# A change to a kernel

A Trainium2 kernel in raw Bass. Each change is traced through the code before it is run; then its result is given, and at the end why.

## The inputs

From the reference program:

~~~python
kernel_name = 'mk_xattn_ffn_d4_seqx_r8_e3e9dd'
~~~

The reference program's inputs, by name, type and shape:

~~~text
x: float32 [8, 256, 128]
ctx_1024: float32 [8, 256, 128]
fside_1x1xSxS2_0: float32 [1, 1, 256, 256]
mask_1x1xSxS2_ik0: int32 [1, 1, 256, 256]
mask_1x1xSxS2_fk0: float32 [1, 1, 256, 256]
mask_1x1xSxS2_ik1: int32 [1, 1, 256, 256]
L0_xattn_wq_w: float32 [128, 128]
L0_xattn_wq_b: float32 [128]
L0_xattn_wk_w: float32 [128, 128]
L0_xattn_wk_b: float32 [128]
L0_xattn_wv_w: float32 [128, 128]
L0_xattn_wv_b: float32 [128]
L0_xattn_out_w: float32 [128, 128]
L0_xattn_out_b: float32 [128]
L0_ffn_gate_w: float32 [128, 8]
L0_ffn_Wg: float32 [8, 128, 256]
L0_ffn_Wu: float32 [8, 128, 256]
L0_ffn_Wd: float32 [8, 256, 128]
L1_xattn_wq: float32 [128, 16, 8]
L1_xattn_wk: float32 [128, 16, 8]
L1_xattn_wv: float32 [128, 16, 8]
L1_xattn_wo: float32 [16, 8, 128]
L1_ffn_w_ln1: float32 [128]
L1_ffn_Wq: float32 [128, 1024]
L1_ffn_Wkva: float32 [128, 48]
L1_ffn_Wkvb: float32 [16, 512]
L1_ffn_Wo: float32 [1024, 128]
L1_ffn_w_ln2: float32 [128]
L1_ffn_Wgate: float32 [128, 8]
L1_ffn_expert_bias: float32 [8]
L1_ffn_Wg: float32 [8, 128, 64]
L1_ffn_Wu: float32 [8, 128, 64]
L1_ffn_Wd: float32 [8, 64, 128]
L1_ffn_sWg: float32 [1, 128, 64]
L1_ffn_sWu: float32 [1, 128, 64]
L1_ffn_sWd: float32 [1, 64, 128]
L2_xattn_Wq: float32 [128, 128]
L2_xattn_bq: float32 [128]
L2_xattn_Wk: float32 [128, 128]
L2_xattn_bk: float32 [128]
L2_xattn_Wv: float32 [128, 128]
L2_xattn_bv: float32 [128]
L2_xattn_Wo: float32 [128, 128]
L2_xattn_bo: float32 [128]
L2_ffn_Wr: float32 [128, 16]
L2_ffn_br: float32 [16]
L2_ffn_W1: float32 [16, 128, 512]
L2_ffn_W3: float32 [16, 128, 512]
L2_ffn_W2: float32 [16, 512, 128]
L2_ffn_gamma: float32 [16, 128]
L2_ffn_beta: float32 [16, 128]
L3_xattn_wq_w: float32 [128, 128]
L3_xattn_wq_b: float32 [128]
L3_xattn_wk_w: float32 [128, 128]
L3_xattn_wk_b: float32 [128]
L3_xattn_wv_w: float32 [128, 128]
L3_xattn_wv_b: float32 [128]
L3_xattn_wo_w: float32 [128, 128]
L3_xattn_wo_b: float32 [128]
L3_ffn_w_gate: float32 [384, 128]
L3_ffn_w_up: float32 [384, 128]
L3_ffn_w_down: float32 [128, 384]
~~~

## The kernel

This version passes the check below. Parts that the changes do not touch are left out, as marked.

~~~python
from contextlib import ExitStack, nullcontext
import concourse.bass as bass
from concourse import mybir
P = 128
D = 128
B, S = 8, 256
NT = B * S // P
PAIR = 2 * S
NPAIR = B // 2
TP = PAIR // P
H, HD = 16, 8
G = 4
HG = H // G
VW = HD + 1
EPS = 1e-5
# ... lines 16 to 23 left out
N_CHOSEN = 512 // 8 * 2
class Parts:
    pass
N_CONST = 4
ATTN_SEMS = """ln_partial ln_stats ln_msq pool_vare rstd_ready xn_ready xn_turned xnt_ready ctx_copied k_projected q_projected
# ... lines 29 to 35 stand in the diff
    SC, PT, PV, MI = c.SC, c.PT, c.PV, c.MI
    scale = 1.0 if kind == "alibi" else HD ** -0.5
    DUOS = H
    PER_B = DUOS // 2
    VD = 32 if mla else HD
    SLOT = 64 if mla else 32
    OT_H = P // SLOT
# ... lines 43 to 49 stand in the diff
        T_BLOCKS = ((0, 0), (0, 1), (1, 0), (1, 1))
    KEYS = (P, S) if mla else (S, S)
    def ot_of_step(st):
        u = st - 2
# ... lines 54 to 75 stand in the diff
        s = stage_sems(nc, scope, name, ATTN_SEMS)
        scope.callback(clear_sems, nc, s)
# ... lines 78 to 93 stand in the diff
        A.pt = sb("pt", [P, 2, 2, 4, P])
        A.ot = sb("ot", [P, S])
        A.rec = sb("rec", [P, 2, OT_H])
        A.attn = sb("attn", [P, 2, 2, H * VD])
        A.attnt = sb("attnt", [P, NA, P])
        A.m01 = sb("m01", [P, 2, S]) if kind in ("alibi", "mul") else None
        A.alibi = sb("alibi", [P, 2, S], BF16) if kind == "alibi" else None
        A.maskt_f = sb("maskt_f", [P, 2, S]) if kind == "alibi" else None
        A.open_k = sb("open_k", [P, S]) if kind == "alibi" else None
        A.open_q = sb("open_q", [P, 2, S]) if kind == "alibi" else None
        A.ctx = None if mla else sb("ctx", [P, PAIR])
# ... lines 105 to 111 stand in the diff
            nc.gpsimd.memset(A.v[:, :, :, :], 1.0).then_inc(s["qbd_zeroed"], 1)
            nc.gpsimd.memset(A.qbd[:, :, :], 0.0).then_inc(s["qbd_zeroed"], 1)
# ... lines 114 to 135 stand in the diff
                            rows = slice(64 * i, 64 * i + 64)
                            ins_ = nc.gpsimd.tensor_tensor(A.qbd[rows, 2 * t + i, :], A.rot[rows, t % 2, 0, :],
                                                           A.rot[rows, t % 2, 1, :], ALU.add)
                        ins_.then_inc(s["q_ready"], 1)
        @block.tensor
        def _(pe):
            pe.wait_ge(W.loaded, W.n_loaded)
            if kind == "alibi":
# ... lines 144 to 184 stand in the diff
                                pe.wait_ge(s["v_ready"], n * TP + t)
                            nc.tensor.matmul(PV[:, :], A.latent[:, t * P:(t + 1) * P], W.wvb[:, :], start=True, stop=True)\
                                .then_inc(s["v_projected"], 1)
                    pe.wait_ge(s["rope_rotated"], (n + 1) * 2)
                    for t in range(PER_B):
                        if t >= 2:
                            pe.wait_ge(s["k_ready"], n * PER_B + t - 1)
                        nc.tensor.matmul(PT[:, t % 2, :], W.wkb[:, t, :], A.latent[:, :], start=True, stop=True)\
                            .then_inc(s["k_projected"], 1)
                    pe.wait_ge(s["q_ready"], n * PER_B + PER_B)
                    pe.wait_ge(s["k_ready"], n * PER_B + PER_B)
# ... lines 196 to 201 stand in the diff
                        h, bank = hh + i, u % 2 * 2 + i
                        for qt in range(2):
                            q0 = b * S + qt * P
                            out = SC[:, bank, qt * S:qt * S + KEYS[qt]]
                            ins_ = nc.tensor.matmul(out, A.qbd[:, h, q0:q0 + P],
                                                    A.kt[:, h // 2 if mla else h // HG, b * S:b * S + KEYS[qt]],
                                                    start=True, stop=kind != "alibi")
                            if kind == "alibi":
                                ins_ = nc.tensor.matmul(out, c.slope_ident[:, h, :], A.alibi[:, qt, :], start=False, stop=True)
                    ins_.then_inc(s["scores_ready"], 1)
# ... lines 212 to 229 stand in the diff
                            h = hh + i
                            r0 = SLOT * (h % OT_H)
                            q0 = P if mla and kt == 1 else 0
                            src = A.pt[:, u % 2, i, 2 * kt:2 * kt + (S - q0) // P, :].rearrange("p b q -> p (b q)")
# ... lines 234 to 252 stand in the diff
                        ins_ = nc.tensor.matmul(MI[:, 0:D], A.attnt[:, a, :], W.wo[:, a, :], start=a == 0, stop=mla and a == NA - 1)
# ... lines 254 to 278 stand in the diff
            if kind in ("alibi", "mul"):
                nc.vector.tensor_scalar(A.m01[:, :, :], W.mask_i[:, :, :], 0.0, None, ALU.not_equal).then_inc(s["setup"], 1)
            if kind == "alibi":
                nc.vector.tensor_scalar(A.maskt_f[:, :, :], W.maskt_i[:, :, :], 0.0, None, ALU.not_equal).then_inc(s["setup"], 1)
                dve.wait_ge(s["setup"], 2)
                nc.vector.tensor_tensor(W.bias[:, :, :], W.bias[:, :, :], A.m01[:, :, :], ALU.mult).then_inc(s["setup"], 1)
                nc.vector.tensor_tensor(A.open_k[:, :], A.maskt_f[:, 0, :], A.maskt_f[:, 1, :], ALU.add).then_inc(s["setup"], 1)
                nc.vector.tensor_scalar(A.m01[:, :, :], A.m01[:, :, :], 1.0, BIG, ALU.subtract, ALU.mult).then_inc(s["setup"], 1)
                dve.wait_ge(s["setup"], 5)
                nc.vector.tensor_tensor(A.alibi[:, :, :], W.bias[:, :, :], A.m01[:, :, :], ALU.add).then_inc(s["setup"], 1)
                dve.wait_ge(s["open_counted"], 1)
                for b in range(2):
                    nc.vector.tensor_scalar(A.open_q[:, b, :], MI[:, 0:S], 0.0, None, ALU.is_gt).then_inc(s["setup"], 1)
# ... lines 292 to 333 stand in the diff
                            dst, src = A.qbd[rows, g * HG + j, :], SC[rows, g, :]
                            if kind == "alibi":
                                ins_ = nc.vector.scalar_tensor_tensor(dst, src, W.bq[rows, g:g + 1],
                                                                      A.open_q[rows, :, :].rearrange("p b s -> p (b s)"),
                                                                      ALU.add, ALU.mult)
                            else:
                                ins_ = nc.vector.tensor_scalar(dst, src, W.bq[rows, g:g + 1], scale, ALU.add, ALU.mult)
                        ins_.then_inc(s["q_ready"], 1)
                def rotate():
                    dve.wait_ge(s["rope_projected"], n + 1)
                    for k in range(2):
                        nc.vector.tensor_tensor(A.rot[:, 0, k, :], PT[:, k, :], W.rope_k[:, k, :], ALU.mult).then_inc(s["rope_rotated"], 1)
                    dve.wait_ge(s["rope_rotated"], (n + 1) * 2)
                    nc.vector.tensor_tensor(A.rope[:, :], A.rot[:, 0, 0, :], A.rot[:, 0, 1, :], ALU.add).then_inc(s["rope_ready"], 1)
                    dve.wait_ge(s["rope_ready"], n + 1)
                    for t in range(PER_B):
                        dve.wait_ge(s["q_projected"], n * PER_B + t + 1)
                        if t >= 2:
                            dve.wait_ge(s["q_ready"], n * PER_B + t - 1)
                        for k in range(2):
                            nc.vector.tensor_tensor(A.rot[:, t % 2, k, :], SC[:, t % 2 * 2 + k, :], W.rope_q[:, k, :], ALU.mult)\
                                .then_inc(s["q_rotated"], 1)
                    for t in range(PER_B):
                        dve.wait_ge(s["k_projected"], n * PER_B + t + 1)
                        nc.vector.tensor_tensor(A.kt[:, t, :], PT[:, t % 2, :], A.rope[:, :], ALU.add).then_inc(s["k_ready"], 1)
                def mask_and_max(u):
                    dve.wait_ge(s["scores_ready"], n * DUOS + u + 1)
# ... lines 361 to 364 left out
                    else:
                        if u >= 2:
                            dve.wait_ge(s["p_ready"], n * DUOS + u - 1)
# ... lines 368 to 374 left out
                                    ALU.mult if kind == "mul" else ALU.add, ALU.max, A.mx[:, u % 2, i, qt:qt + 1])
                        ins_.then_inc(s["masked"], 1)
                    dve.wait_ge(s["masked"], n * DUOS + u + 1)
                    if kind == "alibi" and u >= 2:
# ... lines 379 to 392 stand in the diff
                    nc.vector.reciprocal(A.rec[:, :, :], pv[:, :, :, VD]).then_inc(s["sum_inverted"], 1)
                    dve.wait_ge(s["sum_inverted"], n * OTS + o + 1)
                    for qt in range(2):
                        ins_ = nc.vector.tensor_tensor(
                            A.attn[:, b, qt, h0 * VD:(h0 + OT_H) * VD].rearrange("p (h w) -> p h w", h=OT_H),
                            pv[:, qt, :, 0:VD], A.rec[:, qt, :].unsqueeze(2).to_broadcast([P, OT_H, VD]), ALU.mult)
# ... lines 399 to 439 stand in the diff
                    if u >= 2:
                        act.wait_ge(s["p_turned"], (n * DUOS + u - 1) * 2)
                    for i in range(2):
                        for qt in range(2):
                            keys = KEYS[qt]
                            src = (SC[:, u % 2 * 2 + i, qt * S:qt * S + keys] if kind == "alibi"
# ... lines 446 to 461 stand in the diff
                    else:
                        for j in range(OT_H):
# ... lines 464 to 483 stand in the diff
    with nc.Block() as block:
        @block.gpsimd
        def _(pool):
            for one in s.values():
# ... lines 488 to 490 left out
def gate_tokens(nc, name, c, s, A, kind, src, w_gate, w_col, E, loaded, n_loaded, bias_row=None, keep_rows=None):
    N_IT = NT // TP
    with nc.Block() as block:
        @block.gpsimd
        def _(pool):
            with loop(pool, N_IT) as it:
                pool.wait_ge(s["stats"], it * TP + TP)
                pool.nop(nofuse=True)
                if kind == "rms":
                    nc.gpsimd.tensor_tensor(A.msq[:, :], A.mv[:, :, 0], A.mv[:, :, 0], ALU.mult).then_inc(s["msq"], 1)
                    pool.wait_ge(s["msq"], it + 1)
                    nc.gpsimd.tensor_tensor(A.vare[:, :], A.msq[:, :], A.mv[:, :, 1], ALU.add).then_inc(s["vare"], 1)
                    pool.wait_ge(s["vare"], it * 2 + 1)
                    pool.nop(nofuse=True)
                    nc.gpsimd.tensor_scalar(A.vare[:, :], A.vare[:, :], EPS, None, ALU.add).then_inc(s["vare"], 1)
                    pool.wait_ge(s["vare"], it * 2 + 2)
                else:
                    nc.gpsimd.tensor_scalar(A.vare[:, :], A.mv[:, :, 1], EPS, None, ALU.add).then_inc(s["vare"], 1)
                    pool.wait_ge(s["vare"], it + 1)
                nc.gpsimd.tensor_tensor(A.rstd[:, :], A.vare[:, :], c.mhalf[:, 0:TP], ALU.pow).then_inc(s["rstd"], 1)
# ... lines 511 to 580 left out
def choose_tokens(nc, c, s, A, E):
    CAP = N_CHOSEN
    ROWS = B * E
    MI, PT = c.MI, c.PT
# ... lines 585 to 665 left out
def run_experts(nc, name, c, s, A, n_exp, unroll, IT, src, dst, subs=1, ln=None):
    CH = NT // TP
    UNITS = unroll * CH
    SC, PT = c.SC, c.PT
    n_it = n_exp // unroll
    with nc.Block() as block:
# ... lines 672 to 681 left out
        def _(pe):
            pe.sem_inc(s["down"], 2 * CH)
            with loop(pe, n_it) as it:
                def gate_up(t):
# ... lines 686 to 688 left out
                    for i in range(IT):
                        k = it * (UNITS * IT) + (t * IT + i)
                        pe.wait_ge(s["h_ready"], k + 1)
                        bank = 2 * ((t * IT + i) % 2)
# ... lines 693 to 695 left out
                def down(t):
# ... lines 697 to 699 left out
                    for tt in range(TP):
                        for sub in range(subs):
                            bank = sub if subs == 2 else t % 2
                            rows = slice(64 * sub, 64 * sub + 64) if subs == 2 else slice(0, P)
# ... lines 704 to 720 left out
        def _(dve):
            dve.sem_inc(s["h_ready"], 2)
            dve.sem_inc(s["added"], 2)
            with loop(dve, n_it) as it:
# ... lines 725 to 732 left out
                def add(t):
                    r, ch = t // CH, t % CH
                    dve.wait_ge(s["down"], it * UNITS + t + 1 + 2 * CH)
                    for tt in range(TP):
                        tile = ch * TP + tt
                        for sub in range(subs):
                            if subs == 2 and sub == 1:
                                dve.wait_ge(s["half_added"], it * (UNITS * TP) + t * TP + tt + 1)
                            bank = sub if subs == 2 else t % 2
# ... lines 742 to 756 left out
    A = Parts()
    A.st = sb(f"{name}_st", [P, TP, 6])
    A.mv = sb(f"{name}_mv", [P, TP, 2])
    A.msq = sb(f"{name}_msq", [P, TP])
    A.vare = sb(f"{name}_vare", [P, TP])
    A.rstd = sb(f"{name}_rstd", [P, TP])
    A.xn = sb(f"{name}_xn", [P, TP, D])
    A.xnt4 = sb(f"{name}_xnt4", [P, TP * P])
    A.logits = sb(f"{name}_logits", [P, NT, E])
    A.prob = sb(f"{name}_prob", [P, NT, E])
    A.r1 = sb(f"{name}_r1", [P, NT])
    A.r2 = sb(f"{name}_r2", [P, NT])
    A.gate = sb(f"{name}_gate", [P, NT, n_col])
    A.wg = sb(f"{name}_wg", [P, 2, IT, P])
    A.wu = sb(f"{name}_wu", [P, 2, IT, P])
    A.wd = sb(f"{name}_wd", [P, 2, IT, D])
    A.sg = sb(f"{name}_sg", [P, 2, PAIR])
    A.h = sb(f"{name}_h", [P, 2, IT, PAIR])
    return A
def expert_choice_ffn(nc, c, a, W):
    E = 8
    with ExitStack() as scope:
        def sb(name, shape, dt=F32):
            return scope.enter_context(nc.sbuf_tensor(name, shape, dt))
        A = moe_tiles(sb, "F0", E, E, 2)
        A.cols, A.rows = sb("F0_cols", [P, 2, B, E]), sb("F0_rows", [B * E, S])
        A.left, A.top8 = sb("F0_left", [B * E, S]), sb("F0_top8", [B * E, 8])
        c.xnt = sb("F0_xnt", [P, B * S])
# ... lines 785 to 789 left out
def shared_and_routed_ffn(nc, c, a, W):
    E, PAIRS = 8, 5
    with ExitStack() as scope:
        def sb(name, shape, dt=F32):
            return scope.enter_context(nc.sbuf_tensor(name, shape, dt))
        A = moe_tiles(sb, "F1", E, 2 * PAIRS, 1)
        A.hot1, A.hot2, A.rest = sb("F1_hot1", [P, NT, E]), sb("F1_hot2", [P, NT, E]), sb("F1_rest", [P, NT, E])
        A.r3, A.r4 = sb("F1_r3", [P, NT]), sb("F1_r4", [P, NT])
        s = stage_sems(nc, scope, "F1", GATE_SEMS + ROUTE_SEMS + EXPERT_SEMS)
        scope.callback(clear_sems, nc, s)
        c.xnt = sb("F1_xnt", [P, B * S])
# ... lines 801 to 814 left out
def place_rows(nc, c, s, A):
    PV, MI = c.PV, c.MI
# ... lines 817 to 886 left out
def run_routed_experts(nc, c, s, A, rows_dram, out_dram):
    SC, PT, PV, MI = c.SC, c.PT, c.PV, c.MI
# ... lines 889 to 895 left out
    with nc.Block() as block:
# ... lines 897 to 904 left out
        def _(pe):
            pe.sem_inc(s["xs_turned"], 2)
            pe.wait_ge(s["weights"], 16 * 5)
            with loop(pe, N_IT) as it:
# ... lines 909 to 927 left out
                def down(r):
                    pe.wait_ge(s["ht_ready"], j0 + r + 2)
                    pe.wait_ge(s["y_normed"], j0 + r + 1)
                    bank = PT[:, 1, 0:D] if r % 2 else PV[:, 0:D]
# ... lines 932 to 977 left out
        def _(dve):
            dve.sem_inc(s["h_ready"], 2)
            dve.sem_inc(s["y_normed"], 2)
            with loop(dve, N_IT) as it:
# ... lines 982 to 986 left out
                def moments(r):
                    bank = PT[:, 1, 0:D] if r % 2 else PV[:, 0:D]
# ... lines 989 to 994 left out
                def normalise(r):
                    bank = PT[:, 1, 0:D] if r % 2 else PV[:, 0:D]
                    dve.wait_ge(s["y_rstd"], j0 + r + 1)
                    nc.vector.tensor_scalar(A.yn[:, r % 2, :], bank, A.ymv[:, r % 2, 0:1], A.yrstd[:, r % 2:r % 2 + 1],
                                            ALU.subtract, ALU.mult).then_inc(s["y_normed"], 1)
# ... lines 1000 to 1048 left out
def routed_ffn(nc, c, a, W):
    rows_dram = nc.dram_tensor("routed_rows", (TILES * P, D), F32, kind="Internal").ap()
    out_dram = nc.dram_tensor("routed_out", (TILES * P, D), F32, kind="Internal").ap()
    with ExitStack() as scope:
        def sb(name, shape, dt=F32):
            return scope.enter_context(nc.sbuf_tensor(f"F2_{name}", shape, dt))
        s = stage_sems(nc, scope, "F2", GATE_SEMS + ROUTE_SEMS + PLACE_SEMS + ["xs_even", "xs_odd", "ys_even", "ys_odd"])
        scope.callback(clear_sems, nc, s)
        A = Parts()
        A.prob = sb("prob", [P, NT, E2])
        A.hot1 = sb("hot1", [P, NT, E2])
        A.hot2 = sb("hot2", [P, NT, E2])
        A.rest = sb("rest", [P, NT, E2])
        A.logits = sb("logits", [P, NT, E2])
        A.r1 = sb("r1", [P, NT])
        A.r2 = sb("r2", [P, NT])
        A.r3 = sb("r3", [P, NT])
        A.r4 = sb("r4", [P, NT])
        A.w1 = sb("weight1", [P, NT])
        A.w2 = sb("weight2", [P, NT])
        A.pos = sb("pos", [P, 2, NT], I32)
        A.expert = sb("expert", [P, TILES], I32)
        gw1, gw2 = A.w1, A.w2
        with ExitStack() as inner:
            def sbi(name, shape, dt=F32):
                return inner.enter_context(nc.sbuf_tensor(f"F2_{name}", shape, dt))
# ... lines 1075 to 1097 left out
            with ExitStack() as early:
                def sbe(name, shape, dt=F32):
                    return early.enter_context(nc.sbuf_tensor(f"F2_{name}", shape, dt))
# ... lines 1101 to 1105 left out
            with ExitStack() as early:
                def sbe(name, shape, dt=F32):
                    return early.enter_context(nc.sbuf_tensor(f"F2_{name}", shape, dt))
# ... lines 1109 to 1129 left out
def quantised_ffn(nc, c, a):
    SC, PT, PV, MI = c.SC, c.PT, c.PV, c.MI
    N = B * S
    XS, US, GS, GG, OS = range(5)
    with ExitStack() as scope:
        def sb(name, shape, dt=F32):
            return scope.enter_context(nc.sbuf_tensor(f"F3_{name}", shape, dt))
        s = stage_sems(nc, scope, "F3", QUANT_SEMS)
        scope.callback(clear_sems, nc, s)
        st, mv = sb("ln_stats", [P, NT, 6]), sb("ln_moments", [P, NT, 2])
        vare, rstd = sb("ln_variance", [P, NT]), sb("ln_rstd", [P, NT])
# ... lines 1141 to 1153 left out
            nc.gpsimd.tensor_tensor(rstd[:, :], vare[:, :], c.mhalf[:, 0:NT], ALU.pow).then_inc(s["rstd"], 1)
# ... lines 1155 to 1317 left out
def build(nc, a, out):
    with ExitStack() as top:
        def sb(name, shape, dt=F32):
            return top.enter_context(nc.sbuf_tensor(name, shape, dt))
        def sem(name):
            return top.enter_context(nc.semaphore(name))
        c = Parts()
        c.x = sb("x", [P, NT, D])
        c.ctx = sb("ctx_t", [P, B * S])
        c.ident = sb("ident", [P, P])
        c.mhalf = sb("mhalf", [P, NT])
# ... lines 1329 to 1334 left out
        c.xnt = None
        c.const_ready = sem("const_ready")
        c.SC = top.enter_context(nc.psum_tensor("SC", [P, 4, 512], F32))
        c.PT = top.enter_context(nc.psum_tensor("PT", [P, 2, 512], F32))
        c.PV = top.enter_context(nc.psum_tensor("PV", [P, 512], F32))
        c.MI = top.enter_context(nc.psum_tensor("MI", [P, 512], F32))
        x_loaded, out_stored, zeroed = sem("x_loaded"), sem("out_stored"), sem("zeroed")
        W = []
# ... lines 1343 to 1363 left out
        F1.w_ln = sb("F1_w_ln", [P, 1])
        F1.bias = sb("F1_bias", [1, 8])
# ... lines 1366 to 1369 left out
        F2w.bias = sb("F2_bias", [1, E2])
# ... lines 1371 to 1373 left out
        def sbm(name, shape, dt=F32):
            return latent_scope.enter_context(nc.sbuf_tensor(name, shape, dt))
        M = Parts()
        M.wq = sbm("M_wq", [P, 8, P])
# ... lines 1378 to 1380 left out
        M.wlat = sbm("M_wlat", [P, P])
# ... lines 1382 to 1386 left out
        M.bias = sbm("M_bias", [P, 2, S])
        M.w_ln = sbm("M_w_ln", [P, 1])
# ... lines 1389 to 1446 left out
def lay_out(i):
# ... lines 1448 to 1466 left out
    for l, (wq, wk, wv, wo, bq, bk, bv, bo) in enumerate(layers):
# ... lines 1468 to 1501 left out
    wq, wkva, wkvb = i["L1_ffn_Wq"], i["L1_ffn_Wkva"], i["L1_ffn_Wkvb"]
# ... lines 1503 to 1544 left out
~~~

## The check

Each version is built for the chip and then run in the instruction-level simulator with its race detector on. The run must end, and the outputs must be finite and agree with the reference within bounds. A version can fail by a data race, a semaphore race, a deadlock, NaN or inf, wrong values, a read of memory that it has not written, or a refusal by the build. The simulator fills memory that was never written with NaN and refuses most reads of bytes that still belong to an earlier tile.

## Change 1, to the kernel above

~~~diff
--- before.py
+++ after.py
@@ -29,7 +29,7 @@
     k_ready q_ready v_projected v_ready scores_ready masked max_ready p_ready p_turned pt_low_ready pt_high_ready
     values_weighed ot_ready ot_turned mi_read sum_inverted attn_ready attn_turned attnt_ready out_projected x_updated setup
     qbd_zeroed open_counted h_partial h_stats latent_projected latent_ready rope_projected rope_rotated rope_ready
-    q_rotated""".split()
+    q_rotated q_odd_ready bq_scaled""".split()
 def attention(nc, c, W, name, kind):
     mla = kind == "mla"
     ident, ones_row = c.ident, c.ones_row
@@ -43,7 +43,8 @@
     OTS = 2 * H // OT_H
     VM = VD + 1 if mla else SLOT
     NA = H * VD // P
-    JOBS = 1 + OTS + 4 * 2
+    JOBS = OTS + 4 * 2
+    LATE = 5
     if mla:
         T_BLOCKS = ((0, 0), (0, 1), (1, 1))
     else:
@@ -54,22 +55,23 @@
         return u // (OT_H // 2) if 0 <= u < DUOS and (u + 1) % (OT_H // 2) == 0 else None
     def tail_of_step(st):
         for b in range(2):
-            if st - (PER_B * (b + 1) - 1) in (3, 4):
-                return b, st - (PER_B * (b + 1) - 1) - 3
+            qt = st - (PER_B * (b + 1) - 1) - (3 if mla else 4)
+            if qt in (0, 1):
+                return b, qt
         return None
     def mi_job(what, at):
-        n = 1
-        for st in range(DUOS + 4):
+        n = 0
+        for st in range(DUOS + LATE):
             if tail_of_step(st) is not None:
                 if (what, at) == ("turn_attn", tail_of_step(st)):
                     return n
                 n += 1
+            if tail_of_step(st) is not None:
+                if (what, at) == ("project", tail_of_step(st)):
+                    return n
+                n += 1
             if ot_of_step(st) is not None:
                 if (what, at) == ("turn_back", ot_of_step(st)):
-                    return n
-                n += 1
-            if tail_of_step(st) is not None:
-                if (what, at) == ("project", tail_of_step(st)):
                     return n
                 n += 1
     with ExitStack() as scope:
@@ -78,16 +80,17 @@
         def sb(nm, shape, dt=F32):
             return scope.enter_context(nc.sbuf_tensor(f"{name}_{nm}", shape, dt))
         A = Parts()
-        A.st = sb("st", [P, TP, 6])
-        A.mv = sb("mv", [P, TP, 2])
-        A.vare = sb("vare", [P, TP])
-        A.rstd = sb("rstd", [P, TP])
-        A.xn = sb("xn", [P, TP, D])
-        A.xnt = sb("xnt", [P, PAIR])
+        A.st = sb("st", [P, NT, 6])
+        A.mv = sb("mv", [P, NT, 2])
+        A.vare = sb("vare", [P, NT])
+        A.rstd = sb("rstd", [P, NT])
+        A.xnt = sb("xnt", [P, NPAIR, PAIR])
         A.qbd = sb("qbd", [P, H, PAIR])
         A.kt = sb("kt", [P, PER_B if mla else G, PAIR])
         A.v = sb("v", [P, TP, H, VM])
         A.y = sb("y", [P, 2, 2, 2, S]) if kind != "alibi" else None
+        def xn(tt):
+            return A.y[:, tt // 8, tt // 4 % 2, tt // 2 % 2, tt % 2 * D:(tt % 2 + 1) * D] if mla else c.h[:, tt, :]
         A.mx = sb("mx", [P, 2, 2, 2])
         A.nmx = sb("nmx", [P, 2, 2, 2])
         A.p = sb("p", [P, 2, 2, 2, S])
@@ -105,7 +108,8 @@
         A.latent = sb("latent", [P, PAIR]) if mla else None
         A.rot = sb("rot", [P, 2, 2, PAIR]) if mla else None
         A.rope = sb("rope", [P, PAIR]) if mla else None
-        A.msq = sb("msq", [P, TP]) if mla else None
+        A.msq = sb("msq", [P, NT]) if mla else None
+        A.bq_scaled = sb("bq_scaled", [P, G]) if kind in ("add", "mul") else None
         block = scope.enter_context(nc.Block())
         @block.gpsimd
         def _(pool):
@@ -114,22 +118,20 @@
             if mla:
                 nc.gpsimd.memset(A.ot[:, :], 0.0).then_inc(s["qbd_zeroed"], 1)
                 pool.wait_ge(s["qbd_zeroed"], 3)
-            with pool.Fori(0, NPAIR) as n:
-                pool.wait_ge(s["ln_stats"], n * TP + TP)
-                pool.nop(nofuse=True)
-                nc.gpsimd.tensor_scalar(A.vare[:, :], A.mv[:, :, 1], EPS, None, ALU.add).then_inc(s["pool_vare"], 1)
-                pool.wait_ge(s["pool_vare"], n * (3 if mla else 1) + 1)
-                nc.gpsimd.tensor_tensor(A.rstd[:, :], A.vare[:, :], c.mhalf[:, 0:TP], ALU.pow).then_inc(s["rstd_ready"], 1)
-                if mla:
-                    pool.wait_ge(s["h_stats"], n * TP + TP)
-                    nc.gpsimd.tensor_tensor(A.msq[:, :], A.mv[:, :, 0], A.mv[:, :, 0], ALU.mult).then_inc(s["ln_msq"], 1)
-                    pool.wait_ge(s["ln_msq"], n + 1)
-                    nc.gpsimd.tensor_tensor(A.vare[:, :], A.msq[:, :], A.mv[:, :, 1], ALU.add).then_inc(s["pool_vare"], 1)
-                    pool.wait_ge(s["pool_vare"], n * 3 + 2)
-                    pool.nop(nofuse=True)
-                    nc.gpsimd.tensor_scalar(A.vare[:, :], A.vare[:, :], EPS, None, ALU.add).then_inc(s["pool_vare"], 1)
-                    pool.wait_ge(s["pool_vare"], n * 3 + 3)
-                    nc.gpsimd.tensor_tensor(A.rstd[:, :], A.vare[:, :], c.mhalf[:, 0:TP], ALU.pow).then_inc(s["rstd_ready"], 1)
+            pool.wait_ge(s["ln_stats"], NT)
+            nc.gpsimd.tensor_scalar(A.vare[:, :], A.mv[:, :, 1], EPS, None, ALU.add).then_inc(s["pool_vare"], 1)
+            pool.wait_ge(s["pool_vare"], 1)
+            nc.gpsimd.tensor_tensor(A.rstd[:, :], A.vare[:, :], c.mhalf[:, :], ALU.pow).then_inc(s["rstd_ready"], 1)
+            if mla:
+                pool.wait_ge(s["h_stats"], NT)
+                nc.gpsimd.tensor_tensor(A.msq[:, :], A.mv[:, :, 0], A.mv[:, :, 0], ALU.mult).then_inc(s["ln_msq"], 1)
+                pool.wait_ge(s["ln_msq"], 1)
+                nc.gpsimd.tensor_tensor(A.vare[:, :], A.msq[:, :], A.mv[:, :, 1], ALU.add).then_inc(s["pool_vare"], 1)
+                pool.wait_ge(s["pool_vare"], 2)
+                nc.gpsimd.tensor_scalar(A.vare[:, :], A.vare[:, :], EPS, None, ALU.add).then_inc(s["pool_vare"], 1)
+                pool.wait_ge(s["pool_vare"], 3)
+                nc.gpsimd.tensor_tensor(A.rstd[:, :], A.vare[:, :], c.mhalf[:, :], ALU.pow).then_inc(s["rstd_ready"], 1)
+                with pool.Fori(0, NPAIR) as n:
                     for t in range(PER_B):
                         pool.wait_ge(s["q_rotated"], (n * PER_B + t + 1) * 2)
                         for i in range(2):
@@ -144,41 +146,52 @@
                 pe.wait_ge(c.const_ready, N_CONST)
                 pe.wait_ge(s["setup"], 6)
                 nc.tensor.matmul(MI[:, 0:S], c.ones_mat[:, :], A.open_k[:, :], start=True, stop=True).then_inc(s["open_counted"], 1)
-            with pe.Fori(0, NPAIR) as n:
-                pe.wait_ge(s["xn_ready"], n * TP + TP)
+            for m in range(NPAIR):
+                pe.wait_ge(s["xn_ready"], m * TP + TP)
                 for tt in range(TP):
-                    ins_ = nc.tensor.transpose(MI[:, tt * P:(tt + 1) * P], A.xn[:, tt, :], ident[:, :])
+                    ins_ = nc.tensor.transpose(SC[:, m, tt * P:(tt + 1) * P], xn(m * TP + tt), ident[:, :])
                 ins_.then_inc(s["xn_turned"], 1)
+            pe.wait_ge(s["xnt_ready"], NPAIR)
+            def attend(n, first=False, end=False):
+                xnt = None if end else A.xnt[:, 0, :] if first else A.xnt[:, bass.ds(n, 1), :].rearrange("p o t -> p (o t)")
                 def project_cross():
+                    for g in range(G):
+                        nc.tensor.matmul(SC[:, g, :], W.wq[:, g, :], xnt, start=True, stop=True).then_inc(s["q_projected"], 1)
                     pe.wait_ge(s["ctx_copied"], n + 1)
-                    for g, bank in enumerate((PT[:, 0, :], PT[:, 1, :], PV[:, :])):
+                    if not first:
+                        pe.wait_ge(s["pt_low_ready"], n * DUOS)
+                        pe.wait_ge(s["pt_high_ready"], n * DUOS)
+                    for g, bank in enumerate((PT[:, 0, :], PT[:, 1, :], SC[:, 0, :], SC[:, 1, :])):
+                        if g >= 2:
+                            pe.wait_ge((s["q_ready"], s["q_ready"] if kind == "alibi" else s["q_odd_ready"])[g - 2],
+                                       n * G + g - 1 if kind == "alibi" else n * 2 + 1)
                         nc.tensor.matmul(bank, W.wk[:, g, :], A.ctx[:, :], start=True, stop=True).then_inc(s["k_projected"], 1)
-                    pe.wait_ge(s["xnt_ready"], n + 1)
-                    for g in range(G):
-                        nc.tensor.matmul(SC[:, g, :], W.wq[:, g, :], A.xnt[:, :], start=True, stop=True).then_inc(s["q_projected"], 1)
-                    pe.wait_ge(s["k_ready"], n * G + 1)
-                    nc.tensor.matmul(PT[:, 0, :], W.wk[:, 3, :], A.ctx[:, :], start=True, stop=True).then_inc(s["k_projected"], 1)
-                    pe.wait_ge(s["k_ready"], n * G + 2)
+                    pe.wait_ge(s["q_ready"], n * G + 3 if kind == "alibi" else n * 2 + 2)
                     for tt in range(TP):
-                        out = PT[:, 1, tt * D:(tt + 1) * D]
+                        out = SC[:, 2, tt * D:(tt + 1) * D]
                         nc.tensor.matmul(out, A.ctx[:, tt * P:(tt + 1) * P], W.wv[:, :], start=True, stop=False)
                         ins_ = nc.tensor.matmul(out, ones_row[:, :], W.brow[:, 0, :], start=False, stop=True)
                     ins_.then_inc(s["v_projected"], 1)
-                    pe.wait_ge(s["q_ready"], n * G + G)
                     pe.wait_ge(s["k_ready"], n * G + G)
-                    pe.wait_ge(s["v_ready"], n + 1)
+                    if kind == "alibi":
+                        pe.wait_ge(s["q_ready"], n * G + G)
+                    else:
+                        pe.wait_ge(s["q_odd_ready"], n * 2 + 2)
                 def project_latent():
-                    pe.wait_ge(s["xnt_ready"], n + 1)
-                    nc.tensor.matmul(PV[:, :], W.wlat[:, :], A.xnt[:, :], start=True, stop=True).then_inc(s["latent_projected"], 1)
+                    if not first:
+                        pe.wait_ge(s["ot_ready"], n * OTS)
+                        pe.wait_ge(s["pt_low_ready"], n * DUOS)
+                        pe.wait_ge(s["pt_high_ready"], n * DUOS)
+                    nc.tensor.matmul(PV[:, :], W.wlat[:, :], xnt, start=True, stop=True).then_inc(s["latent_projected"], 1)
                     for k, w in enumerate((W.wkr, W.wks)):
-                        ins_ = nc.tensor.matmul(PT[:, k, :], w[:, :], A.xnt[:, :], start=True, stop=True)
+                        ins_ = nc.tensor.matmul(PT[:, k, :], w[:, :], xnt, start=True, stop=True)
                     ins_.then_inc(s["rope_projected"], 1)
                     pe.wait_ge(s["latent_ready"], n + 1)
                     for t in range(PER_B):
                         if t >= 2:
                             pe.wait_ge(s["q_rotated"], (n * PER_B + t - 1) * 2)
                         for k, w in enumerate((W.wq, W.wqs)):
-                            ins_ = nc.tensor.matmul(SC[:, t % 2 * 2 + k, :], w[:, t, :], A.xnt[:, :], start=True, stop=True)
+                            ins_ = nc.tensor.matmul(SC[:, t % 2 * 2 + k, :], w[:, t, :], xnt, start=True, stop=True)
                         ins_.then_inc(s["q_projected"], 1)
                         if t < TP:
                             if t >= 1:
@@ -196,6 +209,8 @@
                     pe.wait_ge(s["v_ready"], n * TP + TP)
                 def scores(u):
                     b, hh = u // PER_B, u % PER_B * 2
+                    if u == 1 and not mla:
+                        pe.wait_ge(s["v_ready"], n + 1)
                     if u >= 2:
                         pe.wait_ge(s["p_ready"] if kind == "alibi" else s["masked"], n * DUOS + u - 1)
                     for i in range(2):
@@ -212,18 +227,18 @@
                 def turn_probs(u):
                     pe.wait_ge(s["p_ready"], n * DUOS + u + 1)
                     for i, evac in ((0, s["pt_low_ready"]), (1, s["pt_high_ready"])):
-                        if u >= 1:
+                        if u >= 1 or not first:
                             pe.wait_ge(evac, n * DUOS + u)
                         for t, (kt, qt) in enumerate(T_BLOCKS):
                             ins_ = nc.tensor.transpose(PT[:, i, t * P:(t + 1) * P], A.p[:, u % 2, i, qt, kt * P:(kt + 1) * P],
                                                        ident[:, :])
                         ins_.then_inc(s["p_turned"], 1)
-                def weigh_values(u):
+                def weigh_values(u, n):
                     b, hh = u // PER_B, u % PER_B * 2
                     pe.wait_ge(s["pt_low_ready"], n * DUOS + u + 1)
                     pe.wait_ge(s["pt_high_ready"], n * DUOS + u + 1)
                     o = u // (OT_H // 2)
-                    if u % (OT_H // 2) == 0 and o >= 1:
+                    if u % (OT_H // 2) == 0 and (o >= 1 or not first):
                         pe.wait_ge(s["ot_ready"], n * OTS + o)
                     for kt in range(2):
                         for i in range(2):
@@ -234,19 +249,20 @@
                             ins_ = nc.tensor.matmul(PV[r0:r0 + VM, q0:S], A.v[:, 2 * b + kt, h, :], src,
                                                     start=kt == 0, stop=kt == 1)
                     ins_.then_inc(s["values_weighed"], 1)
-                def turn_back(o):
+                def turn_back(o, n):
                     pe.wait_ge(s["ot_ready"], n * OTS + o + 1)
-                    pe.wait_ge(s["mi_read"], n * JOBS + mi_job("turn_back", o))
+                    if mi_job("turn_back", o) or not first:
+                        pe.wait_ge(s["mi_read"], n * JOBS + mi_job("turn_back", o))
                     for qt in range(2):
                         ins_ = nc.tensor.transpose(MI[:, qt * P:(qt + 1) * P], A.ot[:, qt * P:(qt + 1) * P], ident[:, :])
                     ins_.then_inc(s["ot_turned"], 1)
-                def turn_attn(b, qt):
+                def turn_attn(b, qt, n):
                     pe.wait_ge(s["attn_ready"], n * OTS + OTS // 2 * (b + 1))
                     pe.wait_ge(s["mi_read"], n * JOBS + mi_job("turn_attn", (b, qt)))
                     for a in range(NA):
                         ins_ = nc.tensor.transpose(MI[:, a * P:(a + 1) * P], A.attn[:, b, qt, a * P:(a + 1) * P], ident[:, :])
                     ins_.then_inc(s["attn_turned"], 1)
-                def project_out(b, qt):
+                def project_out(b, qt, n):
                     pe.wait_ge(s["attnt_ready"], n * TP + b * 2 + qt + 1)
                     pe.wait_ge(s["mi_read"], n * JOBS + mi_job("project", (b, qt)))
                     for a in range(NA):
@@ -254,25 +270,35 @@
                     if not mla:
                         ins_ = nc.tensor.matmul(MI[:, 0:D], ones_row[:, :], W.brow[:, 1, :], start=False, stop=True)
                     ins_.then_inc(s["out_projected"], 1)
-                if mla:
-                    project_latent()
-                else:
-                    project_cross()
-                scores(0)
-                for st in range(DUOS + 4):
-                    tail, o = tail_of_step(st), ot_of_step(st)
-                    if tail is not None:
-                        turn_attn(*tail)
-                    if st + 1 < DUOS:
-                        scores(st + 1)
+                def step(st, n):
                     if st < DUOS:
                         turn_probs(st)
                     if 1 <= st <= DUOS:
-                        weigh_values(st - 1)
-                    if o is not None:
-                        turn_back(o)
-                    if tail is not None:
-                        project_out(*tail)
+                        weigh_values(st - 1, n)
+                    if tail_of_step(st) is not None:
+                        project_out(*tail_of_step(st), n)
+                    if ot_of_step(st) is not None:
+                        turn_back(ot_of_step(st), n)
+                if not first:
+                    step(DUOS, n - 1)
+                if not end:
+                    (project_latent if mla else project_cross)()
+                    scores(0)
+                for st in range(LATE if end else DUOS):
+                    late = st + DUOS + 1 if st < LATE and not first else 0
+                    if not end and st + 1 < DUOS:
+                        scores(st + 1)
+                    for at, m in ((late, n - 1), (0 if end else st, n)):
+                        if tail_of_step(at) is not None:
+                            turn_attn(*tail_of_step(at), m)
+                    if late:
+                        step(late, n - 1)
+                    if not end:
+                        step(st, n)
+            attend(0, first=True)
+            with pe.Fori(1, NPAIR) as n:
+                attend(n)
+            attend(NPAIR, end=True)
         @block.vector
         def _(dve):
             dve.wait_ge(W.loaded, W.n_loaded)
@@ -292,42 +318,37 @@
                 dve.wait_ge(s["setup"], 8)
             if kind == "mul":
                 dve.wait_ge(s["setup"], 1)
-            with dve.Fori(0, NPAIR) as n:
-                for tt in range(TP):
-                    nc.vector.bn_stats(A.st[:, tt, :], c.x[:, n * TP + tt, :]).then_inc(s["ln_partial"], 1)
-                dve.wait_ge(s["ln_partial"], n * TP + TP)
-                dve.nop(nofuse=True)
-                for tt in range(TP):
-                    nc.vector.bn_aggr(A.mv[:, tt, :], A.st[:, tt, :]).then_inc(s["ln_stats"], 1)
-                dve.wait_ge(s["ln_stats"], n * TP + TP)
-                dve.wait_ge(s["rstd_ready"], n * (2 if mla else 1) + 1)
-                for tt in range(TP):
-                    nc.vector.tensor_scalar(c.h[:, n * TP + tt, :] if mla else A.xn[:, tt, :], c.x[:, n * TP + tt, :],
-                                            A.mv[:, tt, 0:1], A.rstd[:, tt:tt + 1], ALU.subtract, ALU.mult)\
-                        .then_inc(s["h_partial"] if mla else s["xn_ready"], 1)
+            for tt in range(NT):
+                nc.vector.bn_stats(A.st[:, tt, :], c.x[:, tt, :]).then_inc(s["ln_partial"], 1)
+            dve.wait_ge(s["ln_partial"], NT)
+            for tt in range(NT):
+                nc.vector.bn_aggr(A.mv[:, tt, :], A.st[:, tt, :]).then_inc(s["ln_stats"], 1)
+            dve.wait_ge(s["ln_stats"], NT)
+            dve.wait_ge(s["rstd_ready"], 1)
+            for tt in range(NT):
+                nc.vector.tensor_scalar(c.h[:, tt, :], c.x[:, tt, :], A.mv[:, tt, 0:1], A.rstd[:, tt:tt + 1], ALU.subtract, ALU.mult)\
+                    .then_inc(s["h_partial" if mla else "xn_ready"], 1)
+            if mla:
+                dve.wait_ge(s["h_partial"], NT)
+                for tt in range(NT):
+                    nc.vector.bn_stats(A.st[:, tt, :], c.h[:, tt, :]).then_inc(s["h_partial"], 1)
+                dve.wait_ge(s["h_partial"], 2 * NT)
+                for tt in range(NT):
+                    nc.vector.bn_aggr(A.mv[:, tt, :], A.st[:, tt, :]).then_inc(s["h_stats"], 1)
+                dve.wait_ge(s["rstd_ready"], 2)
+                for tt in range(NT):
+                    nc.vector.tensor_scalar(xn(tt), c.h[:, tt, :], A.rstd[:, tt:tt + 1], None, ALU.mult)\
+                        .then_inc(s["xn_ready"], 1)
+            for m in range(NPAIR):
+                dve.wait_ge(s["xn_turned"], m + 1)
                 if mla:
-                    dve.wait_ge(s["h_partial"], n * (2 * TP) + TP)
-                    dve.nop(nofuse=True)
-                    for tt in range(TP):
-                        nc.vector.bn_stats(A.st[:, tt, :], c.h[:, n * TP + tt, :]).then_inc(s["h_partial"], 1)
-                    dve.wait_ge(s["h_partial"], n * (2 * TP) + 2 * TP)
-                    dve.nop(nofuse=True)
-                    for tt in range(TP):
-                        nc.vector.bn_aggr(A.mv[:, tt, :], A.st[:, tt, :]).then_inc(s["h_stats"], 1)
-                    dve.wait_ge(s["rstd_ready"], n * 2 + 2)
-                    for tt in range(TP):
-                        nc.vector.tensor_scalar(A.xn[:, tt, :], c.h[:, n * TP + tt, :], A.rstd[:, tt:tt + 1], None, ALU.mult)\
-                            .then_inc(s["xn_ready"], 1)
-                dve.wait_ge(s["xn_turned"], n + 1)
-                if mla:
-                    nc.vector.tensor_scalar(A.xnt[:, :], MI[:, :], W.w_ln[:, 0:1], None, ALU.mult).then_inc(s["xnt_ready"], 1)
+                    nc.vector.tensor_scalar(A.xnt[:, m, :], SC[:, m, :], W.w_ln[:, 0:1], None, ALU.mult).then_inc(s["xnt_ready"], 1)
                 else:
-                    nc.vector.tensor_copy(A.xnt[:, :], MI[:, :]).then_inc(s["xnt_ready"], 1)
-                dve.wait_ge(s["xnt_ready"], n + 1)
-                dve.sem_inc(s["mi_read"], 1)
+                    nc.vector.tensor_copy(A.xnt[:, m, :], SC[:, m, :]).then_inc(s["xnt_ready"], 1)
+            def attend(n, first=False, end=False):
                 def queries_cross():
                     dve.wait_ge(s["qbd_zeroed"], 2)
-                    for g in range(G):
+                    for g in range(0, G, 1 if kind == "alibi" else 2):
                         dve.wait_ge(s["q_projected"], n * G + g + 1)
                         for j in range(HG):
                             rows = slice(32 * j, 32 * j + 32)
@@ -379,14 +400,14 @@
                         dve.wait_ge(s["p_ready"], n * DUOS + u - 1)
                     nc.vector.tensor_scalar(A.nmx[:, u % 2, :, :], A.mx[:, u % 2, :, :], -1.0, None, ALU.mult)\
                         .then_inc(s["max_ready"], 1)
-                def copy_turned(u):
+                def copy_turned(u, n):
                     dve.wait_ge(s["p_turned"], (n * DUOS + u) * 2 + 1)
                     if u >= 2:
                         dve.wait_ge(s["values_weighed"], n * DUOS + u - 1)
                     nb = len(T_BLOCKS)
                     nc.vector.tensor_copy(A.pt[:, u % 2, 0, 0:nb, :], PT[:, 0, 0:nb * P].rearrange("p (a c) -> p a c", a=nb))\
                         .then_inc(s["pt_low_ready"], 1)
-                def normalise(o):
+                def normalise(o, n):
                     b, h0 = o // (OTS // 2), o % (OTS // 2) * OT_H
                     dve.wait_ge(s["ot_turned"], n * OTS + o + 1)
                     pv = MI[:, 0:2 * P].rearrange("p (q h w) -> p q h w", q=2, h=OT_H)
@@ -399,41 +420,66 @@
                     ins_.then_inc(s["attn_ready"], 1)
                     dve.wait_ge(s["attn_ready"], n * OTS + o + 1)
                     dve.sem_inc(s["mi_read"], 1)
-                def add_to_x(b, qt):
+                def add_to_x(b, qt, n):
                     dve.wait_ge(s["out_projected"], n * TP + b * 2 + qt + 1)
                     xt = (c.h if mla else c.x)[:, n * TP + (b * 2 + qt), :]
                     nc.vector.tensor_tensor(xt, xt, MI[:, 0:D], ALU.add).then_inc(s["mi_read"], 1)
-                if mla:
-                    rotate()
-                else:
-                    queries_cross()
-                for st in range(DUOS + 4):
-                    if st < DUOS:
+                def step(st, n):
+                    if 1 <= st <= DUOS:
+                        copy_turned(st - 1, n)
+                    if tail_of_step(st - 1) is not None:
+                        add_to_x(*tail_of_step(st - 1), n)
+                    if ot_of_step(st - 1) is not None:
+                        normalise(ot_of_step(st - 1), n)
+                if not first:
+                    step(DUOS, n - 1)
+                if not end:
+                    (rotate if mla else queries_cross)()
+                for st in range(LATE if end else DUOS):
+                    if not end:
                         mask_and_max(st)
-                    if 1 <= st <= DUOS:
-                        copy_turned(st - 1)
-                    if ot_of_step(st) is not None:
-                        normalise(ot_of_step(st))
-                    if tail_of_step(st) is not None:
-                        add_to_x(*tail_of_step(st))
+                    if st < LATE and not first:
+                        step(st + DUOS + 1, n - 1)
+                    if not end:
+                        step(st, n)
+            attend(0, first=True)
+            with dve.Fori(1, NPAIR) as n:
+                attend(n)
+            attend(NPAIR, end=True)
         @block.scalar
         def _(act):
             act.wait_ge(W.loaded, W.n_loaded)
             act.wait_ge(s["qbd_zeroed"], 3 if mla else 1)
-            with act.Fori(0, NPAIR) as n:
-                if mla:
+            if kind in ("add", "mul"):
+                nc.scalar.activation(A.bq_scaled[:, :], W.bq[:, :], ACT.Copy, scale=scale).then_inc(s["bq_scaled"], 1)
+                act.wait_ge(s["bq_scaled"], 1)
+                act.wait_ge(s["qbd_zeroed"], 2)
+            def attend(n, first=False, end=False):
+                def latents_and_values():
                     act.wait_ge(s["latent_projected"], n + 1)
                     nc.scalar.copy(A.latent[:, :], PV[:, :]).then_inc(s["latent_ready"], 1)
                     for tt in range(TP):
                         act.wait_ge(s["v_projected"], n * TP + tt + 1)
                         nc.scalar.copy(A.v[:, tt, :, 0:VD], PV[:, :].rearrange("p (h w) -> p h w", h=H)).then_inc(s["v_ready"], 1)
-                else:
-                    nc.scalar.copy(A.ctx[:, :], c.ctx[:, bass.ts(n, PAIR)]).then_inc(s["ctx_copied"], 1)
-                    for g, bank in enumerate((PT[:, 0, :], PT[:, 1, :], PV[:, :], PT[:, 0, :])):
+                def queries_keys_values():
+                    src = c.ctx[:, 0:PAIR] if first else c.ctx[:, bass.ts(n, PAIR)]
+                    nc.scalar.copy(A.ctx[:, :], src).then_inc(s["ctx_copied"], 1)
+                    def queries(g):
+                        act.wait_ge(s["q_projected"], n * G + g + 1)
+                        for j in range(HG):
+                            rows = slice(32 * j, 32 * j + 32)
+                            ins_ = nc.scalar.activation(A.qbd[rows, g * HG + j, :], SC[rows, g, :], ACT.Identity,
+                                                        bias=A.bq_scaled[rows, g:g + 1], scale=scale)
+                        ins_.then_inc(s["q_odd_ready"], 1)
+                    if kind != "alibi":
+                        queries(1)
+                    for g, bank in enumerate((PT[:, 0, :], PT[:, 1, :], SC[:, 0, :], SC[:, 1, :])):
+                        if g == 2 and kind != "alibi":
+                            queries(3)
                         act.wait_ge(s["k_projected"], n * G + g + 1)
                         nc.scalar.activation(A.kt[:, g, :], bank, ACT.Identity, bias=W.bk[:, g:g + 1]).then_inc(s["k_ready"], 1)
                     act.wait_ge(s["v_projected"], n + 1)
-                    nc.scalar.copy(A.v[:, :, :, 0:HD], PT[:, 1, :].rearrange("p (t h w) -> p t h w", t=TP, h=H))\
+                    nc.scalar.copy(A.v[:, :, :, 0:HD], SC[:, 2, :].rearrange("p (t h w) -> p t h w", t=TP, h=H))\
                         .then_inc(s["v_ready"], 1)
                 def exponentials(u):
                     act.wait_ge(s["max_ready"], n * DUOS + u + 1)
@@ -446,16 +492,16 @@
                                    else A.y[:, u % 2, i, qt, 0:keys])
                             ins_ = nc.scalar.activation(A.p[:, u % 2, i, qt, 0:keys], src, ACT.Exp, bias=A.nmx[:, u % 2, i, qt:qt + 1])
                     ins_.then_inc(s["p_ready"], 1)
-                def copy_turned(u):
+                def copy_turned(u, n):
                     act.wait_ge(s["p_turned"], (n * DUOS + u) * 2 + 2)
                     if u >= 2:
                         act.wait_ge(s["values_weighed"], n * DUOS + u - 1)
                     nb = len(T_BLOCKS)
                     nc.scalar.copy(A.pt[:, u % 2, 1, 0:nb, :], PT[:, 1, 0:nb * P].rearrange("p (a c) -> p a c", a=nb))\
                         .then_inc(s["pt_high_ready"], 1)
-                def copy_product(o):
+                def copy_product(o, n):
                     act.wait_ge(s["values_weighed"], n * DUOS + (o + 1) * (OT_H // 2))
-                    if o >= 1:
+                    if o >= 1 or not first:
                         act.wait_ge(s["ot_turned"], n * OTS + o)
                     if not mla:
                         ins_ = nc.scalar.copy(A.ot[:, :], PV[:, 0:S])
@@ -464,20 +510,33 @@
                             rows = slice(SLOT * j, SLOT * j + VM)
                             ins_ = nc.scalar.copy(A.ot[rows, :], PV[rows, 0:S])
                     ins_.then_inc(s["ot_ready"], 1)
-                def copy_attn(b, qt):
+                def copy_attn(b, qt, n):
                     act.wait_ge(s["attn_turned"], n * TP + b * 2 + qt + 1)
                     nc.scalar.copy(A.attnt[:, :, :], MI[:, 0:NA * P].rearrange("p (a q) -> p a q", a=NA)).then_inc(s["attnt_ready"], 1)
                     act.wait_ge(s["attnt_ready"], n * TP + b * 2 + qt + 1)
                     act.sem_inc(s["mi_read"], 1)
-                for st in range(DUOS + 4):
+                def step(st, n):
                     if tail_of_step(st) is not None:
-                        copy_attn(*tail_of_step(st))
-                    if st < DUOS:
+                        copy_attn(*tail_of_step(st), n)
+                    if ot_of_step(st) is not None:
+                        copy_product(ot_of_step(st), n)
+                    if 1 <= st <= DUOS:
+                        copy_turned(st - 1, n)
+                if not first:
+                    step(DUOS, n - 1)
+                if not end:
+                    (latents_and_values if mla else queries_keys_values)()
+                for st in range(LATE if end else DUOS):
+                    if not end:
                         exponentials(st)
-                    if 1 <= st <= DUOS:
-                        copy_turned(st - 1)
-                    if ot_of_step(st + 1) is not None:
-                        copy_product(ot_of_step(st + 1))
+                    if st < LATE and not first:
+                        step(st + DUOS + 1, n - 1)
+                    if not end:
+                        step(st, n)
+            attend(0, first=True)
+            with act.Fori(1, NPAIR) as n:
+                attend(n)
+            attend(NPAIR, end=True)
 def stage_sems(nc, scope, name, names):
     return {n: scope.enter_context(nc.semaphore(f"{name}_{n}")) for n in names}
 def clear_sems(nc, s):
~~~

### Trace

1. Hunks in order.
- Semaphores: adds `q_odd_ready`, `bq_scaled`. `JOBS` loses its 1; `LATE = 5`.
- `tail_of_step`: 4 steps late for cross kinds, still 3 for mla. `mi_job` now orders turn_attn, project, turn_back.
- Tiles: statistics widen to NT; `xnt` becomes [P, 4, 512]; `A.xn` gives way to slices of `A.y` (mla) or `c.h`; `A.msq` widens; `A.bq_scaled` is new.
- Pool: variance and rstd once, outside the loop; only the mla query addition stays in Fori.
- PE: norm transposes go to SC banks 0..3; K goes to PT 0, PT 1, SC 0, SC 1; V goes to SC bank 2; `attend` runs the late steps of pair n-1 inside pair n.
- DVE: norms up front, `step` trails by one, and cross query groups 1 and 3 move to ACT.
- ACT: `latents_and_values` or `queries_keys_values` follows `step(DUOS, n - 1)`; `copy_product` is now at `ot_of_step(st)`.

2. Constants. For cross kinds SLOT = 32, OT_H = 4, OTS = 8, JOBS = 16; `ot_of_step` is set at st 3, 5, ..., 17. Tails sit at 11, 12, 19, 20. For mla SLOT = 64, OT_H = 2, OTS = 16, JOBS = 24; `ot_of_step(st)` = st - 2 for st 2..17. Tails sit at 10, 11, 18, 19. With LATE = 5 the steps reach 20, so every job is counted: 8 + 8 and 16 + 8.

3. Do the MI jobs of two pairs cross? For cross kinds, trip st = 3 issues `turn_attn` and `project_out` for late 20, then `step(3, n)` issues `turn_back(0, n)`, waiting for `mi_read` n*16. DVE at st = 4 runs `step(21, n-1)`, which adds tail 20, then `step(4, n)`, which normalises product 0. The order is the same. For mla, late 19 is at st = 2 and `turn_back(0, n)` follows it in that trip. Each job waits for the previous one, so no two increments of `mi_read` compete for a wait.

4. Norm phase. PE writes SC[:, m] after `xn_ready` m*4 + 4. DVE copies after `xn_turned` m + 1. PE passes `pe.wait_ge(s["xnt_ready"], NPAIR)` before any projection reuses SC. Pool waits for `ln_stats` 16 and DVE for `rstd_ready` 1 before reading rstd; mla waits for 2 on the second use. In mla, is `A.rstd` overwritten while DVE reads it? Pool's second write follows `h_stats` 16, which follows `h_partial` 16 from those readers. This closes. Whether `c.h` has space in cross stages depends on omitted lines.

5. Cross projection. K group 2 overwrites SC bank 0 after the first `q_ready` of the pair (n*2 + 1, or n*4 + 1 for alibi). Group 3 overwrites bank 1 after `q_odd_ready` n*2 + 1, or `q_ready` n*4 + 2. V takes bank 2 after `q_ready` n*2 + 2, or n*4 + 3. The end of the projection waits for `k_ready` n*4 + 4 and for the remaining query group, and `scores(1)`, first to touch bank 2, waits for `v_ready` n + 1. PT is guarded by both evacuation counts at n*16. ACT and DVE use different banks for queries: 1 and 3 against 0 and 2. `bq_scaled` is written and waited for before use.

6. Can cross kinds stall at the pair boundary? PE runs `weigh_values(15, n-1)` first. It needs `pt_low_ready` and `pt_high_ready` n*16, which DVE and ACT produce in their own `step(16, n-1)`, before their projection work. `project_cross` does not wait for `ot_ready`, because it leaves PV alone. The final `copy_product(7)` can therefore happen later, at step 17. The overwrite of A.v is behind `v_projected`, which PE issues after `weigh_values(15)`; the Trainium skill's tensor-engine page says matmuls complete in program order. No stall arises.

7. The same boundary for mla, pair 0 into pair 1, n = 1. PE in `attend(0)` ends with `step(15, 0)`. Then `step(16, 0)` does `weigh_values(15, 0)` and `turn_back(14, 0)`. The first needs `ot_ready` 15 (0*16 + 15); the second needs `ot_ready` 15 too.

8. ACT at that point: `step(15, 0)` did `copy_product(13)`, so `ot_ready` = 14. `step(16, 0)` does `copy_product(14)`, gated by `values_weighed` 15 and `ot_turned` 14, both produced by PE's step 15. `ot_ready` becomes 15. It then does `copy_turned(15)`, so `pt_high_ready` = 16. PE passes both calls of its step 16: DVE's `step(16, 0)` gives `pt_low_ready` 16 and normalises product 13.

9. PE enters `project_latent()` with n = 1. The first line is `if not first: pe.wait_ge(s["ot_ready"], n * OTS)`, that is `ot_ready` >= 16. Only `copy_product(15, 0)` can make the sixteenth increment. Where is it? `ot_of_step(17)` = 15, and ACT calls it from `step(st + DUOS + 1, n - 1)` at st = 0 in the loop of `attend(1)`.

10. What stands before that loop on ACT? `(latents_and_values if mla else queries_keys_values)()`. Its first line is `act.wait_ge(s["latent_projected"], n + 1)`, a wait for 2. The increment comes from PE's `nc.tensor.matmul(PV[:, :], W.wlat[:, :], ...)`, placed after the wait for `ot_ready` 16. At this moment `latent_projected` = 1 and `ot_ready` = 15. PE waits for ACT and ACT waits for PE.

11. Could another engine supply either increment? `ot_ready` is incremented only in `copy_product` and `latent_projected` only in `project_latent`. DVE stops in `rotate()` on `rope_projected` 2, behind the same PE wait; Pool stops on `q_rotated`. An engine's stream waits in order, so no later increment can overtake. The cycle is certain on every schedule.

12. Is the mla kind built? Latent branches are live in the code, `M.wq`, `M.wlat` and `M.bias` are allocated in `build`, and `lay_out` reads `L1_ffn_Wkva`. The call itself is in omitted lines, but these weights indicate that such a layer runs.

13. Remaining reuse: `A.pt` slot 0 of the next pair is written after PE has passed `weigh_values(15)`; `A.ot` is guarded by `ot_turned` n*OTS. No race shows in the cross kinds.

14. Weighing: no earlier certain fault appears in the printed cross path. The forecast is a hang in the mla attention at the start of its second pair: PE on `ot_ready` 16, ACT on `latent_projected` 2. The cross kinds escape since they keep their projections off PV.

Verdict before the run: it deadlocks (chance of passing: 4 in 100).

### Result

The version deadlocked.

~~~text
DeadlockException: Deadlock detected!
simulate(): machine quiescent with 10 timeline(s) still parked — deadlock:
  Core 0: PE waits for ACT, ACT waits for PE.
  The program has branches, so an instruction said to be still to come may never run.
  Core 0: PE is stuck at I-6610 (EventSemaphore, just before kernel.py:185): AM_ot_ready (Sem253) is 15 and must be >= 16. ACT I-8508 (TensorCopy, kernel.py:511) adds 1 on each pass of its loop, and ACT is stuck in that loop at I-8519; 17 more instructions would add to it.
  Core 0: ACT is stuck at I-8519 (TensorCopy, kernel.py:460): AM_latent_projected (Sem145) is 1 and must be >= 2. PE I-6617 (Matmult, kernel.py:185) would add 1, but comes 2 instructions after I-6610, where PE is stuck.
  Core 0: PL is stuck at I-6047 (TensorTensor, kernel.py:139): AM_q_rotated (Sem140) is 16 and must be >= 18. DVE I-7757 (TensorTensor, kernel.py:375) would add 1, but comes 5 instructions after I-7745, where DVE is stuck; 15 more instructions would add to it.
  Core 0: SP is stuck at I-8885 (EventSemaphore): barrier_Pool_Activation_PE_DVE_SP_
~~~

## Trying a fix

Steps 9 and 10 found this fault: PE's I-6610 needs `AM_ot_ready` 16 but sees 15, while ACT's I-8519 needs `AM_latent_projected` 2 but sees 1. The sixteenth `copy_product` must precede `latents_and_values` on ACT; dropping PE's wait would expose PV.

~~~diff
--- before.py
+++ after.py
@@ -525,4 +525,6 @@
                 if not first:
                     step(DUOS, n - 1)
+                    if mla:
+                        step(DUOS + 1, n - 1)
                 if not end:
                     (latents_and_values if mla else queries_keys_values)()
@@ -530,5 +532,5 @@
                     if not end:
                         exponentials(st)
-                    if st < LATE and not first:
+                    if (st >= 1 or not mla) and st < LATE and not first:
                         step(st + DUOS + 1, n - 1)
                     if not end:
~~~

ACT's step 17 holds only `copy_product(15)`, which needs `values_weighed` 16 and `ot_turned` 15 of the old pair. PE's step 16 supplies both before `project_latent`, so `ot_ready` reaches 16. The trip at `st` 0 skips the moved step, so no count doubles. The later MI jobs still follow one another. The main risk is a second fault in the remaining mla pairs or in stages that the hang kept from running. Chance of passing: 84 in 100.

The patched version passed the check.

The pass confirms that the cycle is gone and that the later mla pairs and stages run; the patched version was not run on a chip. The patch cures the fault: PE's `PV` wait stays, and every semaphore keeps its count. It moves only ACT's mla step 17, from after `exponentials(0)` to before `latents_and_values`, where PE's wait needs it. Moving the mla projections off `PV` could be another, larger mend (not tried).

## Why change 1 failed

Each engine runs its own instruction stream and meets the others only through semaphores, as the Trainium skill's architecture page states. So the last increment that guards `PV` has to stand, in ACT's stream, before ACT's wait for the matmul that overwrites `PV`. Before the change, all of a pair's `copy_product` calls finished on ACT, at `ot_of_step(st + 1)`, ahead of the next pair's `latent_projected` wait. A chip would hang too (not run).

The trace in hindsight. Steps 7 to 11 decided the case and hold. Step 1 is too broad where it says that cross query groups 1 and 3 move to ACT: this is so for `add` and `mul` only, since `range(0, G, 1 if kind == "alibi" else 2)` keeps all four groups on DVE for `alibi`. Step 5 is too broad in the same way where it gives ACT banks 1 and 3 for the queries: for `alibi`, DVE reads all four banks. The verdict rests on neither. Step 12 inferred from the M weights and `lay_out` that an mla layer is built, since the call is in left-out lines; the waits on `AM_` semaphores settle that. Step 4 left the space of `c.h` in the cross stages open; the pass of the patched version settles it. Step 11's DVE wait on `rope_projected` is consistent with the message, which does not name that semaphore. The run of the patched version showed no second fault.

To carry over. When the tail of one loop trip is moved into the next, check for each new wait at the trip boundary that the last increment it needs stands, on the producing engine, before any wait of that engine that depends, directly or through another engine, on work behind the new wait. Repeat the count for each kind, since here only the one projecting through `PV` stalls.
